# A change to a kernel

A Trainium2 kernel in raw Bass. Each change is traced through the code before it is run; then its result is given, and at the end why.

## The inputs

The reference program's inputs, by name, type and shape:

~~~text
x: float32 [1, 2048, 256]
ctx_1024: float32 [1, 1601, 256]
mask_BxSxS2_ik0: int32 [1, 2048, 1601]
g_xattn: float32 [2]
g_ffn: float32 [2]
L0_xattn_wq: float32 [256, 256]
L0_xattn_bq: float32 [256]
L0_xattn_wk: float32 [256, 256]
L0_xattn_bk: float32 [256]
L0_xattn_wv: float32 [256, 256]
L0_xattn_bv: float32 [256]
L0_xattn_wo: float32 [256, 256]
L0_xattn_bo: float32 [256]
L0_ffn_w1s: float32 [256, 1024]
L0_ffn_w2s: float32 [256, 1024]
L0_ffn_w3s: float32 [1024, 256]
L0_ffn_W1: float32 [8, 256, 1024]
L0_ffn_W2: float32 [8, 256, 1024]
L0_ffn_W3: float32 [8, 1024, 256]
L0_ffn_Wg: float32 [256, 8]
L1_xattn_wq: float32 [256, 256]
L1_xattn_bq: float32 [256]
L1_xattn_wk: float32 [256, 256]
L1_xattn_bk: float32 [256]
L1_xattn_wv: float32 [256, 256]
L1_xattn_bv: float32 [256]
L1_xattn_wo: float32 [256, 256]
L1_xattn_bo: float32 [256]
L1_ffn_W_gate_router: float32 [256, 8]
L1_ffn_expert_bias: float32 [8]
L1_ffn_Wg: float32 [8, 256, 192]
L1_ffn_Wu: float32 [8, 256, 192]
L1_ffn_Wd: float32 [8, 192, 256]
L1_ffn_Wg_s: float32 [256, 192]
L1_ffn_Wu_s: float32 [256, 192]
L1_ffn_Wd_s: float32 [192, 256]
~~~

## The kernel

This version passes the check below. Parts that the changes do not touch are left out, as marked.

~~~python
from contextlib import ExitStack
import concourse.bass as bass
from concourse import mybir
F32 = mybir.dt.float32
BF16 = mybir.dt.bfloat16
I32 = mybir.dt.int32
ALU = mybir.AluOpType
ACT = mybir.ActivationFunctionType
AX = mybir.AxisListType
P = 128
T = 2048
D = 256
S = 1601
H = 16
DK = D // H
DB = D // P
QT = T // P
KT = -(-S // P)
CH = 512
NC = T // CH
HALF = 1024
PART = 3
# ... lines 23 to 32 stand in the diff
def keys_of(kt):
    return min(P, S - kt * P)
def wait(eng, sem, value, apart=False):
    if isinstance(value, int):
        if value > 0:
            eng.wait_ge(sem, value)
    else:
        eng.wait_ge(sem, value)
        if apart:
            eng.nop(nofuse=True)
class Scope:
    used = []
    def __init__(self, nc, ctx, stage):
        self.nc, self.ctx, self.stage = nc, ctx, stage
    def sb(self, name, shape, dt):
        return self.ctx.enter_context(self.nc.sbuf_tensor(f"{self.stage}_{name}", shape, dt))
    def ps(self, name, shape, dt):
        return self.ctx.enter_context(self.nc.psum_tensor(f"{self.stage}_{name}", shape, dt))
    def sem(self, name):
        made = self.ctx.enter_context(self.nc.semaphore(f"{self.stage}_{name}"))
        Scope.used.append(made.num)
        return made
def clear_semaphores(nc):
    numbers = sorted(set(Scope.used))
    Scope.used.clear()
    runs = []
    for n in numbers:
        if runs and runs[-1][1] == n:
            runs[-1][1] = n + 1
        else:
            runs.append([n, n + 1])
    with nc.Block() as block:
        @block.gpsimd
        def _(pool):
            for first, end in runs:
                pool.sem_clear(range(first, end))
def make_constants(nc, io, const):
    with ExitStack() as ctx:
        sc = Scope(nc, ctx, "const")
        filled, made, gates_in, gated = sc.sem("filled"), sc.sem("made"), sc.sem("gates_in"), sc.sem("gated")
        raw = sc.sb("raw_gates", [P, 4], F32)
        block = ctx.enter_context(nc.Block())
        @block.gpsimd
        def _(pool):
            pool.memset(const["ident"][:, :], 0.0).then_inc(filled, 1)
            pool.memset(const["ident_bf"][:, :], 0.0).then_inc(filled, 1)
            for n, m in enumerate((const["ident"], const["ident_bf"])):
                pool.wait_ge(filled, n + 1)
                pool.affine_select(out=m[:, :], in_=m[:, :], compare_op=ALU.not_equal, fill=1.0, base=0,
                                   pattern=[[-1, P]], channel_multiplier=1).then_inc(made, 1)
            pool.memset(const["ones"][:, :], 1.0).then_inc(filled, 1)
            pool.memset(const["earlier"][:, :], 1.0).then_inc(filled, 1)
            pool.wait_ge(filled, 4)
            pool.affine_select(out=const["earlier"][:, :], in_=const["earlier"][:, :], compare_op=ALU.is_gt, fill=0.0,
                               base=0, pattern=[[1, P]], channel_multiplier=-1).then_inc(made, 1)
            pool.wait_ge(made, 3)
            for n in range(const["number"].shape[1]):
                pool.memset(const["number"][:, n:n + 1], float(n)).then_inc(made, 1)
        @block.sync
        def _(sp):
            for n, g in enumerate(("g_xattn", "g_ffn")):
                sp.dma_start(raw[:, 2 * n:2 * n + 2],
                             io[g].rearrange("(a n) -> a n", a=1).broadcast_to([P, 2])).then_inc(gates_in, 16)
        @block.scalar
        def _(act):
            act.wait_ge(gates_in, 32)
            act.activation(const["gates"][:, :], raw[:, :], ACT.Tanh).then_inc(gated, 1)
def prepare_context(nc, io, const, scratch):
    with ExitStack() as ctx:
        sc = Scope(nc, ctx, "ctx")
# ... lines 103 to 119 left out
        turned, copied = sc.sem("turned"), sc.sem("copied")
# ... lines 121 to 125 left out
        block = ctx.enter_context(nc.Block())
        KCH = PIECES
        @block.gpsimd
        def _(pool):
            pool.memset(zeros[:, :, :], 0.0).then_inc(zeroed, 1)
        @block.sync
        def _(sp):
# ... lines 133 to 144 left out
            for l in range(2):
                for part in range(PART):
                    sp.wait_ge(split, 5 * l + (1, 3, 5)[part])
                    for b in range(DB):
                        sp.dma_start(scratch["k"][l, part, b * P:(b + 1) * P, :], k_part[:, part, b]).then_inc(stored, 16)
            sp.wait_ge(v_added, KT)
            for l in range(2):
                sp.dma_start(scratch["v"][l, 0:(KT - 1) * P, :].rearrange("(t p) d -> p t d", p=P),
                             v_out[:, 0:KT - 1, l]).then_inc(stored, 16)
                sp.dma_start(scratch["v"][l, (KT - 1) * P:S, :], v_out[0:keys_of(KT - 1), KT - 1, l]).then_inc(stored, 16)
# ... lines 155 to 159 left out
        def _(pe):
            pe.wait_ge(w_in, 16 * NW)
            for n in range(NW):
                if n >= 2:
                    pe.wait_ge(copied, n - 1)
# ... lines 165 to 168 left out
                last.then_inc(turned, 1)
            pe.wait_ge(b_in, 64)
            last = pe.transpose(bank[2][:, 0:4 * DB], b_nat[:, :], const["ident"][0:4 * DB, 0:4 * DB]).then_inc(turned, 1)
            pe.wait_ge(c_in, 32)
            for kt in range(KT):
                if kt >= 2:
                    pe.wait_ge(c_copied, kt - 1)
                kn = keys_of(kt)
# ... lines 177 to 180 left out
            pe.wait_ge(copied, NW + 1)
            pe.wait_ge(c_copied, KT)
            for n, (l, b, c) in enumerate(k_tiles()):
                if n >= 2:
                    pe.wait_ge(k_copied, n - 1)
                k0, kn = KCH[c]
# ... lines 187 to 190 left out
            for kt in range(KT):
                if kt >= 2:
                    pe.wait_ge(v_added, kt - 1)
                kn = keys_of(kt)
# ... lines 195 to 199 left out
        def _(act):
            act.dma_start(c_nat[:, 0:KT - 1], io["ctx_1024"][0, 0:(KT - 1) * P, :].rearrange("(t p) d -> p t d", p=P))\
                .then_inc(c_in, 16)
            act.dma_start(c_nat[0:keys_of(KT - 1), KT - 1], io["ctx_1024"][0, (KT - 1) * P:S, :]).then_inc(c_in, 16)
            for l in range(2):
                for dst, name in ((bv[:, l], f"L{l}_xattn_bv"), (const["bo"][:, l], f"L{l}_xattn_bo")):
                    act.dma_start(dst, io[name].rearrange("(a n) -> a n", a=1).broadcast_to([P, D])).then_inc(bv_in, 16)
            for n in range(NW):
                l, w = divmod(n, 4)
                dst = (const["wq_t"][:, l], wk_t[:, l], wv_t[:, :, l], const["wo_t"][:, l])[w]
                act.wait_ge(turned, n + 1)
                act.activation(dst, bank[n % 2][:, :].rearrange("p (b d) -> p b d", b=DB), ACT.Copy).then_inc(copied, 1)
            act.wait_ge(turned, NW + 1)
            act.activation(const["bqk"][:, :], bank[2][:, 0:4 * DB], ACT.Copy).then_inc(copied, 1)
            act.wait_ge(copied, NW + 1)
            for n, (l, b, c) in enumerate(k_tiles()):
                k0, kn = KCH[c]
# ... lines 217 to 222 left out
        def _(dve):
            for kt in range(KT):
                kn = keys_of(kt)
# ... lines 226 to 237 left out
            for kt in range(KT):
                kn = keys_of(kt)
                dve.wait_ge(v_ready, kt + 1)
                dve.tensor_tensor(v_out[0:kn, kt].rearrange("p l d -> p (l d)"), bank[6 + kt % 2][0:kn, :],
                                  bv[0:kn].rearrange("p l d -> p (l d)"), ALU.add).then_inc(v_added, 1)
def split_parts(dve, full, rest, parts, split, base):
    dve.tensor_copy(parts[0], full).then_inc(split, 1)
    dve.wait_ge(split, base + 1)
    dve.tensor_tensor(rest, full, parts[0], ALU.subtract).then_inc(split, 1)
    dve.wait_ge(split, base + 2)
    dve.tensor_copy(parts[1], rest).then_inc(split, 1)
    dve.wait_ge(split, base + 3)
# ... lines 250 to 284 stand in the diff
        @block.scalar
        def _(act):
# ... lines 287 to 293 stand in the diff
        sc = Scope(nc, ctx, stage)
        LD = 4
        x_in = sc.sb("x_in", [P, QT, D], F32)
        stats = sc.sb("stats", [P, QT, 6], F32)
        mv = sc.sb("mv", [P, QT, 2], F32)
        var = sc.sb("var", [P, QT], F32)
        std = sc.sb("std", [P, QT], F32)
        inv = sc.sb("inv", [P, QT], F32)
        bank = [sc.ps(f"bank{n}", [P, CH], F32) for n in range(4)]
        landed = [sc.sem(f"landed{n}") for n in range(LD)]
        counted, spread, stable, rooted, inverted = (sc.sem(n) for n in ("counted", "spread", "stable", "rooted", "inverted"))
        scaled, turned = sc.sem("scaled"), sc.sem("turned")
        copied = [sc.sem("copied_dve"), sc.sem("copied_act")]
        block = ctx.enter_context(nc.Block())
# ... lines 308 to 310 left out
        def _(sp):
            for n in range(LD):
                sp.dma_start(x_in[:, n * per:(n + 1) * per], x_tiles[:, n * per:(n + 1) * per]).then_inc(landed[n], 16)
        def copy_out(n, copy, eng):
            eng.wait_ge(turned, n + 1)
            copy(x_nt[:, :, 2 * n * P:2 * (n + 1) * P].rearrange("p b (t q) -> p t b q", t=2),
                 bank[n % 4][:, :].rearrange("p (t b q) -> p t b q", t=2, b=DB)).then_inc(copied[n % 2], 1)
        @block.vector
        def _(dve):
            for t in range(QT):
                if t % per == 0:
                    dve.wait_ge(landed[t // per], 16)
                dve.bn_stats(stats[:, t], x_in[:, t]).then_inc(counted, 1)
            for t in range(QT):
                dve.wait_ge(counted, t + 1)
                dve.bn_aggr(mv[:, t], stats[:, t]).then_inc(spread, 1)
            dve.wait_ge(spread, QT)
            dve.tensor_scalar(var[:, :], mv[:, :, 1], 1e-5, None, ALU.add).then_inc(stable, 1)
            dve.wait_ge(rooted, 1)
            dve.reciprocal(inv[:, :], std[:, :]).then_inc(inverted, 1)
            dve.wait_ge(inverted, 1)
            for t in range(QT):
                dve.tensor_scalar(x_n[:, t], x_in[:, t], mv[:, t, 0:1], inv[:, t:t + 1], ALU.subtract, ALU.mult)\
                    .then_inc(scaled, 1)
            for n in range(0, QT // 2, 2):
                copy_out(n, dve.tensor_copy, dve)
        @block.scalar
        def _(act):
            act.wait_ge(stable, 1)
            act.activation(std[:, :], var[:, :], ACT.Sqrt).then_inc(rooted, 1)
            for n in range(1, QT // 2, 2):
                copy_out(n, lambda o, i: act.activation(o, i, ACT.Copy), act)
        @block.tensor
        def _(pe):
            for n in range(QT // 2):
                if n >= 4:
                    pe.wait_ge(copied[n % 2], (n - 4) // 2 + 1)
                for t in (2 * n, 2 * n + 1):
                    pe.wait_ge(scaled, t + 1)
                    for b in range(DB):
                        last = pe.transpose(bank[n % 4][:, ((t % 2) * DB + b) * P:((t % 2) * DB + b + 1) * P],
                                            x_n[:, t, b * P:(b + 1) * P], const["ident"][:, :])
                last.then_inc(turned, 1)
def project_queries(nc, const, scratch, l, x_nt):
    with ExitStack() as ctx:
        sc = Scope(nc, ctx, f"q{l}")
        full = sc.sb("full", [P, DB, T], F32)
        rest = sc.sb("rest", [P, DB, T], F32)
        part = sc.sb("part", [P, PART, DB, T], BF16)
        bank = [sc.ps(f"bank{n}", [P, CH], F32) for n in range(4)]
        ready, added, split, stored = sc.sem("ready"), sc.sem("added"), sc.sem("split"), sc.sem("stored")
        block = ctx.enter_context(nc.Block())
# ... lines 363 to 365 left out
        def _(pe):
            for n, (b, c) in enumerate(tiles):
                if n >= 4:
                    pe.wait_ge(added, n - 3)
                for db in range(DB):
                    last = pe.matmul(bank[n % 4][:, :], const["wq_t"][:, l, db, b * P:(b + 1) * P],
                                     x_nt[:, db, c * CH:(c + 1) * CH], start=(db == 0), stop=(db == DB - 1))
                last.then_inc(ready, 1)
        @block.vector
        def _(dve):
            for n, (b, c) in enumerate(tiles):
                dve.wait_ge(ready, n + 1)
                dve.tensor_scalar(full[:, b, c * CH:(c + 1) * CH], bank[n % 4][:, :],
                                  const["bqk"][:, 2 * l * DB + b:2 * l * DB + b + 1], scale, ALU.add, ALU.mult)\
                    .then_inc(added, 1)
            for b in range(DB):
                dve.wait_ge(added, NC * (b + 1))
                split_parts(dve, full[:, b], rest[:, b], [part[:, n, b] for n in range(PART)], split, 5 * b)
        @block.sync
        def _(sp):
            for b in range(DB):
                for n in range(PART):
# ... lines 388 to 404 stand in the diff
        inv_sum = sc.sb("inv_sum", [P, RING, NC, NC], F32)
        s_bank = [sc.ps(f"s_bank{n}", [P, HALF], F32) for n in range(2)]
        p_bank = [sc.ps(f"p_bank{n}", [P, CH], F32) for n in range(RING)]
        o_bank = sc.ps("o_bank", [P, CH], F32)
        stack_in = [sc.sem(f"stack_in{n}") for n in range(RING)]
        values_in = sc.sem("values_in")
        tail_zero = sc.sem("tail_zero")
        fixed = sc.sem("fixed")
        v_ready = sc.sem("v_ready")
# ... lines 414 to 423 left out
        block = ctx.enter_context(nc.Block())
        LOADS = 9
        GROUPS_K = [(0, 3), (3, 2), (5, 1)]
        GROUPS_Q = [(0, 0), (1, 0), (2, 0), (3, 1), (4, 1), (5, 2)]
        PER = QT * NP
        cuts = [PER * s // KT for s in range(KT + 1)]
        ENTRIES = PER + 2
        assert ENTRIES % RING == 0
        def entries(mx, tail, fresh):
# ... lines 433 to 439 stand in the diff
        def entries_before(i):
            if isinstance(i, int) and i < 2:
                return PER * i
            return i * ENTRIES - 3 if not isinstance(i, int) or i <= H else H * ENTRIES - 1
        def ring_of(i, n):
            return ((entries_before(i) if isinstance(i, int) else 0) + n) % RING
        def bank_of(i, n):
            return p_bank[ring_of(i, n)]
        def iterations(eng, body):
# ... lines 449 to 457 left out
        def score_step(i, slot, s, tail, fresh):
            if s < LATE:
                return (i - 2, (slot - 2) % RING, KT - LATE + s) if tail else None
            return (i - 1, (slot - 1) % RING, s - LATE) if fresh and s < KT else None
        def pv_step(i, slot, s, tail, fresh):
            if s <= LATE:
                return (i - 2, (slot - 2) % RING, KT - LATE + s - 1) if tail else None
            return (i - 1, (slot - 1) % RING, s - 1 - LATE) if fresh else None
        @block.sync
        def _(sp):
# ... lines 468 to 481 stand in the diff
                    prev = (slot - 1) % RING
                    for n in range(PART):
                        sp.dma_start(q_st[ROWS + n:ROWS + n + 1, prev].rearrange("a (t q) -> a t q", q=P),
                                     m_part[:, prev, n, :]).then_inc(max_in, 16)
                if not isinstance(i, int) or i + 1 < H:
                    if tail:
                        wait(sp, score_ready, (i - 1) * (2 * KT), apart=True)
                    load(i + 1, (slot + 1) % RING)
            def loop_body(i, slot, mx, tail, fresh):
                body(i, slot, mx, tail, fresh)
            for i in range(4):
                body(i, i % RING, True, i >= 2, i >= 1)
            with sp.Fori(4, H - RING, RING) as j:
                for u in range(RING):
                    body(j + u, (4 + u) % RING, True, True, True)
            for i in range(H - RING, H + 1):
# ... lines 498 to 511 stand in the diff
                        wait(pool, pv_done, (i - 2) * KT, apart=True)
                    pool.tensor_copy(v_st[:, slot, :, 0:DK], values[:, :, bass.ds(i * DK, DK)]).then_inc(v_ready, 1)
            iterations(pool, body)
        @block.tensor
        def _(pe):
            pe.wait_ge(fixed, 3)
            def entry(i, slot, what, n):
                wait(pe, entry_done, entries_before(i) + (n - RING + 1))
                bank = bank_of(i, n)
# ... lines 521 to 528 left out
                else:
                    t, c = divmod(what, NP)
                    k0, kn = PIECES[c]
# ... lines 532 to 534 left out
            def scores(h, hs, kt, half):
                kn = keys_of(kt)
                if not isinstance(h, int) or 2 * (KT * h + kt) + half >= 2:
                    wait(pe, exp_done, h * (2 * KT) + (2 * kt + half - 1))
# ... lines 539 to 547 left out
            def times_values(h, hs, kt):
                kn = keys_of(kt)
# ... lines 550 to 553 left out
                wait(pe, exp_done, h * (2 * KT) + (2 * kt + 2))
# ... lines 555 to 559 left out
            def body(i, slot, mx, tail, fresh):
                if mx:
                    wait(pe, stack_in[slot], (i - slot) * (16 * LOADS // RING) + 16 * LOADS)
                listed, _ = entries(mx, tail, fresh)
                for s in range(KT):
                    now, before = score_step(i, slot, s, tail, fresh), pv_step(i, slot, s, tail, fresh)
# ... lines 566 to 583 left out
        def _(act):
            def body(i, slot, mx, tail, fresh):
                sums_at = number_of_sums(not isinstance(i, int) or i <= H, True, True)
                for s in range(KT):
                    now = score_step(i, slot, s, tail, fresh)
                    if now:
                        h, hs, kt = now
                        kn = keys_of(kt)
                        if not isinstance(h, int) or KT * h + kt >= RING:
                            wait(act, pv_done, h * KT + (kt - 2))
                        for half in range(2):
# ... lines 595 to 601 stand in the diff
                        act.activation(o_sb[:, :], o_bank[:, :], ACT.Copy).then_inc(o_copied, 1)
            iterations(act, body)
        @block.vector
        def _(dve):
            def piece(i, slot, what, n):
                t, c = divmod(what, NP)
                k0, kn = PIECES[c]
                dst = piece_max[:, slot, t, c:c + 1]
                wait(dve, entry_ready, entries_before(i) + (n + 1), apart=masked)
                if masked:
# ... lines 612 to 614 left out
                else:
                    dve.tensor_reduce(dst, bank_of(i, n)[:, 0:kn], AX.X, ALU.max).then_inc(entry_done, 1)
            def split_max(i, prev, n):
                wait(dve, entry_ready, entries_before(i) + (n + 1))
                turned = bank_of(i, n)[0:QT, 0:P]
                dve.tensor_scalar(m_part[:, prev, 0], turned, -1.0, None, ALU.mult).then_inc(max_split, 1)
                wait(dve, max_split, (i - 1) * 3 + 1)
                dve.scalar_tensor_tensor(out=m_rest[:, :], in0=turned, scalar=-1.0, in1=m_part[:, prev, 0],
                                         op0=ALU.mult, op1=ALU.subtract).then_inc(max_split, 1)
# ... lines 624 to 628 left out
            def norm(i, slot, n):
                wait(dve, entry_ready, entries_before(i) + (n + 1))
                sums = bank_of(i, n)[:, :].rearrange("p (b c v) -> p b c v", b=NC, v=VW)
                dve.reciprocal(inv_sum[:, slot], sums[:, :, :, DK]).then_inc(inverted, 1)
                wait(dve, inverted, i - 1, apart=True)
                out = attn[:, :, bass.ds((i - 2) * DK, DK)].rearrange("p (c b) d -> p b c d", b=NC)
                dve.tensor_tensor(out, sums[:, :, :, 0:DK], inv_sum[:, slot].unsqueeze(3).to_broadcast([P, NC, NC, DK]),
                                  ALU.mult).then_inc(entry_done, 1)
            def body(i, slot, mx, tail, fresh):
                listed, many = entries(mx, tail, fresh)
                for step in listed:
                    for what, n in step:
                        if what == "maxima":
                            split_max(i, (slot - 1) % RING, n)
                        elif what == "sums":
                            norm(i, slot, n)
                        else:
                            piece(i, slot, what, n)
                if mx:
# ... lines 648 to 653 stand in the diff
        x_in = sc.sb("x_in", [P, QT, D], F32)
        a_t = sc.sb("a_t", [P, DB, T], F32)
        biased = sc.sb("biased", [P, 2, D], F32)
        x_out = sc.sb("x_out", [P, QT, D], F32)
        lost = sc.sb("lost", [P, 3, QT], F32)
        t_bank = [sc.ps(f"t_bank{n}", [P, CH], F32) for n in range(4)]
        y_bank = [sc.ps(f"y_bank{n}", [P, D], F32) for n in range(4)]
        landed, marked, turned = sc.sem("landed"), sc.sem("marked"), sc.sem("turned")
        copied = sc.sem("copied")
        ready, with_bias, added, stored = sc.sem("ready"), sc.sem("with_bias"), sc.sem("added"), sc.sem("stored")
        block = ctx.enter_context(nc.Block())
        last_head = (H - 1) % RING
        @block.sync
        def _(sp):
            sp.dma_start(x_in[:, :, :], x_src.rearrange("(t p) d -> p t d", p=P)).then_inc(landed, 16)
            for n in range(4):
                sp.wait_ge(added, 4 * (n + 1))
                sp.dma_start(x_dst.rearrange("(t p) d -> p t d", p=P)[:, 4 * n:4 * n + 4],
                             x_out[:, 4 * n:4 * n + 4]).then_inc(stored, 16)
            sp.wait_ge(stored, 64)
        @block.tensor
        def _(pe):
            def turn(n):
                if n >= 4:
                    pe.wait_ge(copied, n - 3)
# ... lines 679 to 682 left out
                last.then_inc(turned, 1)
            turn(0)
            for n in range(QT // 2):
                if n + 1 < QT // 2:
                    turn(n + 1)
                pe.wait_ge(copied, n + 1)
# ... lines 689 to 696 left out
        def _(act):
            for n in range(QT // 2):
                act.wait_ge(turned, n + 1)
                act.activation(a_t[:, :, 2 * n * P:2 * (n + 1) * P].rearrange("p b (t q) -> p t b q", t=2),
                               t_bank[n % 4][:, :].rearrange("p (t b q) -> p t b q", t=2, b=DB), ACT.Copy)\
                    .then_inc(copied, 1)
        @block.vector
        def _(dve):
            if l == 0:
# ... lines 706 to 708 left out
                dve.tensor_scalar(lost[:, 1], lost[:, 0], 3.0e38, None, ALU.mult).then_inc(marked, 1)
# ... lines 710 to 714 left out
            dve.wait_ge(landed, 16)
            for t in range(QT):
                dve.wait_ge(ready, t + 1)
                dve.scalar_tensor_tensor(out=biased[:, t % 2], in0=y_bank[t % 4][:, :], scalar=lost[:, 2, t:t + 1],
                                         in1=const["bo"][:, l], op0=ALU.add, op1=ALU.add).then_inc(with_bias, 1)
                dve.wait_ge(with_bias, t + 1)
                dve.scalar_tensor_tensor(out=x_out[:, t], in0=biased[:, t % 2], scalar=const["gates"][:, l:l + 1],
                                         in1=x_in[:, t], op0=ALU.mult, op1=ALU.add).then_inc(added, 1)
class Moe:
    def __init__(self, l):
        self.l = l
        self.F, self.FW = (1024, 128) if l == 0 else (192, 96)
        self.FT = self.F // self.FW
        self.HW = min(CH, self.F)
        self.HV = self.F // self.HW
        self.K = l + 1
        self.NS = (self.K * T + E * (P - 1)) // P
        self.pre = f"L{l}_ffn_"
        self.up = [("w1s", "W1"), ("w2s", "W2")] if l == 0 else [("Wg_s", "Wg"), ("Wu_s", "Wu")]
        self.down = ("w3s", "W3") if l == 0 else ("Wd_s", "Wd")
        self.router = "Wg" if l == 0 else "W_gate_router"
        self.func = ACT.Gelu if l == 0 else ACT.Silu
def route_and_share(nc, io, const, scratch, m, x_nt, x_n, acc, place, weight, slot_expert):
    l, F, FW, FT, NS, K = m.l, m.F, m.FW, m.FT, m.NS, m.K
    with ExitStack() as ctx:
        sc = Scope(nc, ctx, f"share{l}")
# ... lines 741 to 750 left out
        sums = sc.sb("sums", [P, 2, QT, E], F32)
        total = sc.sb("total", [P, QT, E], F32)
# ... lines 753 to 755 left out
        ends = sc.sb("ends", [P, 2, E], F32)
# ... lines 757 to 776 left out
        block = ctx.enter_context(nc.Block())
        tiles = [(c, f) for c in range(NC) for f in range(FT)]
        @block.sync
        def _(sp):
            sp.dma_start(w_rt[:, :, :], io[m.pre + m.router].rearrange("(b p) e -> p b e", p=P)).then_inc(router_in, 16)
            if l == 1:
                sp.dma_start(bias[:, :], io[m.pre + "expert_bias"].rearrange("(a n) -> a n", a=1).broadcast_to([P, E]))\
                    .then_inc(router_in, 16)
            for n in range(2):
                sp.dma_start(w_up[:, n], io[m.pre + m.up[n][0]].rearrange("(b p) f -> p b f", p=P)).then_inc(w_in, 16)
            sp.dma_start(w_dn[:, :, :], io[m.pre + m.down[0]].rearrange("(b p) f -> p b f", p=FW)).then_inc(w_in, 16)
        @block.gpsimd
        def _(pool):
            pool.wait_ge(placed, K)
            for k in range(K):
                for t in range(QT):
                    pool.indirect_dma_start(scratch["sorted"][l][:, :],
                                            bass.IndirectOffsetOnAxis(ap=place[:, k, t:t + 1], axis=0),
                                            x_n[:, t], None).then_inc(scattered, 16)
            pool.wait_ge(scattered, 16 * K * QT)
# ... lines 797 to 831 left out
        def _(act):
            act.wait_ge(logits_ready, 1)
            act.activation(scores[:, :, :], r_bank[:, :, :], ACT.Copy if l == 0 else ACT.Sigmoid).then_inc(logits_act, 1)
            for n, (c, f) in enumerate(tiles):
                act.wait_ge(gate_up[0], n + 1)
                if n >= 2:
                    act.wait_ge(hid_ready, n - 1)
                act.activation(g_act[:, n % 2], a_bank[n % 2][0:FW, :], m.func).then_inc(activated, 1)
        @block.vector
        def _(dve):
# ... lines 842 to 877 left out
            def place_tokens():
                dve.wait_ge(ranked, 1)
                then(dve.tensor_copy(total[:, :, :], c_bank[:, 1]))
                src, now = total[:, :, :], 0
                d = 1
                while d < QT:
# ... lines 884 to 886 left out
                    src, now, d = dst, 1 - now, 2 * d
# ... lines 888 to 926 left out
def run_slots(nc, io, const, scratch, m, slot_expert):
# ... lines 928 to 930 left out
    with ExitStack() as ctx:
        sc = Scope(nc, ctx, f"slots{l}")
# ... lines 933 to 955 left out
        block = ctx.enter_context(nc.Block())
        assert NS % 2 == 1
        first = lambda s, n=1: isinstance(s, int) and s < n
# ... lines 959 to 1133 left out
def collect(nc, const, scratch, m, acc, place, weight, x_src, x_dst):
    l, K = m.l, m.K
    with ExitStack() as ctx:
        sc = Scope(nc, ctx, f"collect{l}")
        back = sc.sb("back", [P, K, QT, D], F32)
        x_in = sc.sb("x_in", [P, QT, D], F32)
        x_landed, summed, final, stored = sc.sem("x_landed"), sc.sem("summed"), sc.sem("final"), sc.sem("stored")
        gathered = const["gathered"][l]
        block = ctx.enter_context(nc.Block())
        @block.gpsimd
        def _(pool):
            for t in range(QT):
                for k in range(K):
                    pool.indirect_dma_start(back[:, k, t], None, scratch["back"][l][:, :],
                                            bass.IndirectOffsetOnAxis(ap=place[:, k, t:t + 1], axis=0))\
                        .then_inc(gathered[t], 16)
            for t in range(QT):
                pool.wait_ge(gathered[t], 16 * K)
        @block.sync
        def _(sp):
            sp.dma_start(x_in[:, :, :], x_src.rearrange("(t p) d -> p t d", p=P)).then_inc(x_landed, 16)
            for n in range(4):
                sp.wait_ge(final, 4 * (n + 1))
                sp.dma_start(x_dst.rearrange("(t p) d -> p t d", p=P)[:, 4 * n:4 * n + 4],
                             acc[:, 4 * n:4 * n + 4]).then_inc(stored, 16)
            sp.wait_ge(stored, 64)
        @block.vector
        def _(dve):
            dve.wait_ge(x_landed, 16)
            for t in range(QT):
                dve.wait_ge(gathered[t], 16 * K)
                for k in range(K):
                    if l == 0:
                        dve.tensor_tensor(acc[:, t], acc[:, t], back[:, k, t], ALU.add).then_inc(summed, 1)
                    else:
                        dve.scalar_tensor_tensor(out=acc[:, t], in0=back[:, k, t], scalar=weight[:, k, t:t + 1],
                                                 in1=acc[:, t], op0=ALU.mult, op1=ALU.add).then_inc(summed, 1)
                    dve.wait_ge(summed, K * t + k + 1)
                dve.scalar_tensor_tensor(out=acc[:, t], in0=acc[:, t], scalar=const["gates"][:, 2 + l:3 + l],
                                         in1=x_in[:, t], op0=ALU.mult, op1=ALU.add).then_inc(final, 1)
def flamingo_kernel(nc, io, out):
    Scope.used.clear()
    scratch = {
        "k": nc.dram_tensor("k_parts", [2, PART, D, S], BF16, kind="Internal").ap(),
        "q": nc.dram_tensor("q_parts", [PART, D, T], BF16, kind="Internal").ap(),
        "v": nc.dram_tensor("v_rows", [2, S, D], F32, kind="Internal").ap(),
        "sorted": [nc.dram_tensor(f"sorted{l}", [Moe(l).NS * P, D], F32, kind="Internal").ap() for l in range(2)],
        "back": [nc.dram_tensor(f"back{l}", [Moe(l).NS * P, D], F32, kind="Internal").ap() for l in range(2)],
# ... lines 1182 to 1184 left out
    with ExitStack() as ctx:
        sc = Scope(nc, ctx, "keep")
        const = {
            "ident": sc.sb("ident", [P, P], F32), "ident_bf": sc.sb("ident_bf", [P, P], BF16),
            "number": sc.sb("number", [P, Moe(1).NS], F32),
            "ones": sc.sb("ones", [P, P], F32),
            "earlier": sc.sb("earlier", [P, P], F32),
            "scattered": [ctx.enter_context(nc.semaphore(f"scattered{l}")) for l in range(2)],
            "gathered": [[ctx.enter_context(nc.semaphore(f"gathered{l}_{t}")) for t in range(QT)] for l in range(2)],
# ... lines 1194 to 1200 left out
        for l in range(2):
            if l:
                clear_semaphores(nc)
            with ExitStack() as part:
                keep = Scope(nc, part, f"keep_q{l}")
                x_nt, x_n = keep.sb("x_nt", [P, DB, T], F32), keep.sb("x_n", [P, QT, D], F32)
                normalise(nc, const, f"norm_q{l}", x_of[2 * l], x_nt, x_n)
                project_queries(nc, const, scratch, l, x_nt)
            with ExitStack() as part:
# ... lines 1210 to 1223 stand in the diff
                m = Moe(l)
                acc = keep.sb("acc", [P, QT, D], F32)
                place, weight = keep.sb("place", [P, m.K, QT], I32), keep.sb("weight", [P, m.K, QT], F32)
                slot_expert = keep.sb("slot_expert", [P, m.NS], I32)
                with ExitStack() as rows:
                    keep_x = Scope(nc, rows, f"keep_x{l}")
                    x_nt, x_n = keep_x.sb("x_nt", [P, DB, T], F32), keep_x.sb("x_n", [P, QT, D], F32)
                    normalise(nc, const, f"norm_f{l}", x_of[2 * l + 1], x_nt, x_n)
                    route_and_share(nc, io, const, scratch, m, x_nt, x_n, acc, place, weight, slot_expert)
# ... lines 1233 to 1239 left out
def kernel(**inputs):
# ... lines 1241 to 1245 left out
    arrays, io = {}, {}
    for name in _INS:
        a = _np.ascontiguousarray(inputs[name])
        arrays[f"in_{name}_dram"] = a
        io[name] = nc.dram_tensor(f"in_{name}_dram", a.shape, _mybir.dt.from_np(a.dtype), kind="ExternalInput").ap()
# ... lines 1251 to 1255 left out
~~~

## The check

Each version is built for the chip and then run in the instruction-level simulator with its race detector on. The run must end, and the outputs must be finite and agree with the reference within bounds. A version can fail by a data race, a semaphore race, a deadlock, NaN or inf, wrong values, a read of memory that it has not written, or a refusal by the build. The simulator fills memory that was never written with NaN and refuses most reads of bytes that still belong to an earlier tile.

## Change 1, to the kernel above

~~~diff
--- before.py
+++ after.py
@@ -23,10 +23,9 @@
 ROWS = 6 * DK
 AUG = ROWS + PART
 PIECES = [(0, 401), (401, 400), (801, 400), (1201, 400)]
-NP = len(PIECES)
 VW = 32
-NEG = -1.0e30
-LATE = 3
+NEG = -float(2 ** 100)
+WINDOW = CH
 E = 8
 RING = 3
 assert sum(n for _, n in PIECES) == S
@@ -250,35 +249,106 @@
     dve.tensor_tensor(rest, rest, parts[1], ALU.subtract).then_inc(split, 1)
     dve.wait_ge(split, base + 4)
     dve.tensor_copy(parts[2], rest).then_inc(split, 1)
-def prepare_mask(nc, io, const, mask_q, mask_k):
+class Keys:
+    def __init__(self, first, size, pieces, late, maxima_at):
+        self.first, self.S, self.pieces = first, size, pieces
+        self.KT = -(-size // P)
+        self.late = late
+        self.maxima_at = maxima_at
+        self.copy_at = min(late + 1, self.KT - 2)
+        self.sums_at = self.copy_at + 1
+        assert sum(n for _, n in pieces) == size and self.KT % RING == 1
+    def keys_of(self, kt):
+        return min(P, self.S - kt * P)
+    def slice(self, k0, size):
+        return slice(k0, k0 + size) if isinstance(self.first, int) else bass.ds(self.first + k0, size)
+def scan_mask(nc, io, const, mask_q, window):
     with ExitStack() as ctx:
-        sc = Scope(nc, ctx, "mask")
-        raw = sc.sb("raw", [P, 2, S], I32)
-        FIRST = 8
-        turn = [sc.ps(f"turn{n}", [P, 2 * FIRST * P], BF16) for n in range(2)]
-        landed = [sc.sem("landed0"), sc.sem("landed1")]
-        made, turned, copied = sc.sem("made"), sc.sem("turned"), sc.sem("copied")
+        sc = Scope(nc, ctx, "scan")
+        RAW = 3
+        raw = sc.sb("raw", [P, RAW, S], I32)
+        ones = sc.sb("ones", [P, 1], BF16)
+        key_int = sc.sb("key_int", [1, S], I32)
+        key = sc.sb("key", [1, S], F32)
+        unseen = sc.sb("unseen", [1, 2, S], F32)
+        junk = sc.sb("junk", [1, 2, S], F32)
+        ends = sc.sb("ends", [1, 4], F32)
+        total = sc.ps("total", [1, 4 * CH], F32)
+        landed = [sc.sem(f"landed{n}") for n in range(RAW)]
+        made, one_made, summed, numbered, stepped = (sc.sem(n) for n in ("made", "one_made", "summed", "numbered", "stepped"))
+        FAR = 4096.0
         block = ctx.enter_context(nc.Block())
-        kl = keys_of(KT - 1)
         @block.sync
         def _(sp):
             for t in range(QT):
-                if t >= 2:
-                    sp.wait_ge(made, t - 1)
-                sp.dma_start(raw[:, t % 2], io["mask_BxSxS2_ik0"][0, t * P:(t + 1) * P, :]).then_inc(landed[t % 2], 16)
+                if t >= RAW:
+                    sp.wait_ge(made, t - RAW + 1)
+                sp.dma_start(raw[:, t % RAW], io["mask_BxSxS2_ik0"][0, t * P:(t + 1) * P, :])\
+                    .then_inc(landed[t % RAW], 16)
+        @block.gpsimd
+        def _(pool):
+            pool.memset(ones[:, :], 1.0).then_inc(one_made, 1)
+            pool.iota(key_int[:, :], pattern=[[1, S]], base=0, channel_multiplier=0).then_inc(numbered, 1)
+            pool.wait_ge(numbered, 1)
+            pool.tensor_copy(key[:, :], key_int[:, :]).then_inc(numbered, 1)
+        @block.tensor
+        def _(pe):
+            pe.wait_ge(one_made, 1)
+            for t in range(QT):
+                pe.wait_ge(made, t + 1)
+                for k0 in range(0, S, CH):
+                    kn = min(CH, S - k0)
+                    last = pe.matmul(total[:, k0:k0 + kn], ones[:, :], mask_q[:, t, k0:k0 + kn], start=(t == 0),
+                                     stop=(t == QT - 1))
+            last.then_inc(summed, 1)
         @block.vector
         def _(dve):
             for t in range(QT):
-                dve.wait_ge(landed[t % 2], 16 * (t // 2 + 1))
-                dve.tensor_scalar(mask_q[:, t], raw[:, t % 2], 0.0, NEG, ALU.is_equal, ALU.mult).then_inc(made, 1)
+                dve.wait_ge(landed[t % RAW], 16 * (t // RAW + 1))
+                dve.tensor_scalar(mask_q[:, t], raw[:, t % RAW], 0.0, NEG, ALU.is_equal, ALU.mult).then_inc(made, 1)
+            dve.wait_ge(summed, 1)
+            dve.wait_ge(numbered, 2)
+            for n in range(2):
+                dve.tensor_scalar(unseen[:, n], total[:, 0:S], NEG * (T - 0.5), (-FAR, FAR)[n], ALU.is_lt, ALU.mult)\
+                    .then_inc(stepped, 1)
+            dve.wait_ge(stepped, 2)
+            dve.tensor_tensor(junk[:, 0], unseen[:, 0], key[:, :], ALU.add).then_inc(stepped, 1)
+            dve.tensor_tensor(junk[:, 1], unseen[:, 1], key[:, :], ALU.add).then_inc(stepped, 1)
+            dve.wait_ge(stepped, 4)
+            dve.tensor_reduce(ends[:, 0:1], junk[:, 1], AX.X, ALU.min).then_inc(stepped, 1)
+            dve.tensor_reduce(ends[:, 1:2], junk[:, 0], AX.X, ALU.max).then_inc(stepped, 1)
+            dve.wait_ge(stepped, 6)
+            dve.tensor_scalar(ends[:, 2:3], ends[:, 0:1], float(S - WINDOW), None, ALU.min).then_inc(stepped, 1)
+            dve.wait_ge(stepped, 7)
+            dve.scalar_tensor_tensor(out=ends[:, 3:4], in0=ends[:, 2:3], scalar=float(WINDOW), in1=ends[:, 1:2],
+                                     op0=ALU.add, op1=ALU.is_gt).then_inc(stepped, 1)
+            dve.wait_ge(stepped, 8)
+            dve.tensor_copy(window[:, :], ends[:, 2:4]).then_inc(stepped, 1)
+def prepare_mask(nc, const, keys, mask_all, mask_q, mask_k):
+    with ExitStack() as ctx:
+        sc = Scope(nc, ctx, f"mask{keys.KT}")
+        KT = keys.KT
+        FIRST = min(8, KT)
+        turn = [sc.ps(f"turn{n}", [P, 2 * FIRST * P], BF16) for n in range(2)]
+        cut, turned, copied = sc.sem("cut"), sc.sem("turned"), sc.sem("copied")
+        block = ctx.enter_context(nc.Block())
+        kl = keys.keys_of(KT - 1)
+        runs = [(p, a, b) for p, a, b in ((P, 0, min(FIRST, KT - 1)), (P, FIRST, KT - 1), (kl, KT - 1, KT)) if a < b]
+        whole = mask_q is mask_all
+        @block.vector
+        def _(dve):
+            if not whole:
+                for t in range(QT):
+                    dve.tensor_copy(mask_q[:, t], mask_all[:, t, keys.slice(0, keys.S)]).then_inc(cut, 1)
         @block.tensor
         def _(pe):
             for t in range(QT):
-                pe.wait_ge(made, t + 1)
+                if not whole:
+                    pe.wait_ge(cut, t + 1)
                 if t >= 2:
-                    pe.wait_ge(copied, 3 * (t - 1))
+                    pe.wait_ge(copied, len(runs) * (t - 1))
                 for kt in range(KT):
-                    kn = keys_of(kt)
+                    kn = keys.keys_of(kt)
                     last = pe.transpose(turn[t % 2][0:kn, kt * P:(kt + 1) * P], mask_q[:, t, kt * P:kt * P + kn],
                                         const["ident_bf"][:, :])
                 last.then_inc(turned, 1)
@@ -287,7 +357,7 @@
             for t in range(QT):
                 act.wait_ge(turned, t + 1)
                 src = turn[t % 2][:, :].rearrange("p (k q) -> p k q", q=P)
-                for p, a, b in ((P, 0, FIRST), (P, FIRST, KT - 1), (kl, KT - 1, KT)):
+                for p, a, b in runs:
                     act.activation(mask_k[0:p, a:b, t * P:(t + 1) * P], src[0:p, a:b], ACT.Copy).then_inc(copied, 1)
 def normalise(nc, const, stage, src, x_nt, x_n):
     with ExitStack() as ctx:
@@ -388,17 +458,19 @@
                     sp.wait_ge(split, 5 * b + (1, 3, 5)[n])
                     sp.dma_start(scratch["q"][n, b * P:(b + 1) * P, :], part[:, n, b]).then_inc(stored, 16)
             sp.wait_ge(stored, 16 * DB * PART)
-def attend(nc, const, scratch, l, attn, row_max, mask_q=None, mask_k=None):
+def attend(nc, const, scratch, l, keys, attn, row_max, mask_q=None, mask_k=None):
     masked = mask_q is not None
+    S, KT, LATE, PIECES, NP, keys_of = keys.S, keys.KT, keys.late, keys.pieces, len(keys.pieces), keys.keys_of
+    tail_rows = S - (KT - 1) * P
     with ExitStack() as ctx:
-        sc = Scope(nc, ctx, f"attend{l}")
+        sc = Scope(nc, ctx, f"attend{l}_{KT}")
         k_st = sc.sb("k_st", [AUG, RING, S], BF16)
         q_st = sc.sb("q_st", [AUG, RING, T], BF16)
         values = sc.sb("values", [P, KT, D], F32)
         v_st = sc.sb("v_st", [P, RING, KT, VW], F32)
         probs = sc.sb("probs", [P, RING, T], F32)
         piece_max = sc.sb("piece_max", [P, RING, QT, NP], F32)
-        junk = sc.sb("junk", [P, RING, 401], BF16)
+        junk = sc.sb("junk", [P, RING, PIECES[0][1]], BF16)
         m_rest = sc.sb("m_rest", [QT, P], F32)
         m_part = sc.sb("m_part", [QT, RING, PART, P], BF16)
         o_sb = sc.sb("o_sb", [P, CH], F32)
@@ -433,7 +505,9 @@
             steps, n = [], 0
             for s in range(KT):
                 now = list(range(cuts[s], cuts[s + 1])) if mx else []
-                now += ["maxima"] * (s == 1 and fresh) + ["sums"] * (s == LATE + 2 and tail)
+                if fresh and s == keys.maxima_at[0]:
+                    now.insert(keys.maxima_at[1] if mx else 0, "maxima")
+                now += ["sums"] * (s == keys.sums_at and tail)
                 steps.append([(what, n + k) for k, what in enumerate(now)])
                 n += len(now)
             return steps, n
@@ -468,14 +542,15 @@
             def load(h, slot):
                 ch = bass.ds(h * DK, DK)
                 for g, n in GROUPS_K:
-                    sp.dma_start(k_st[g * DK:(g + n) * DK, slot], scratch["k"][l, 0:n, ch, :]).then_inc(stack_in[slot], 16)
+                    sp.dma_start(k_st[g * DK:(g + n) * DK, slot], scratch["k"][l, 0:n, ch, keys.slice(0, S)]).then_inc(stack_in[slot], 16)
                 for g, n in GROUPS_Q:
                     sp.dma_start(q_st[g * DK:(g + 1) * DK, slot], scratch["q"][n, ch, :]).then_inc(stack_in[slot], 16)
             load(0, 0)
-            sp.dma_start(values[:, 0:KT - 1], scratch["v"][l, 0:(KT - 1) * P, :].rearrange("(t p) d -> p t d", p=P))\
-                .then_inc(values_in, 16)
-            sp.wait_ge(tail_zero, 1)
-            sp.dma_start(values[0:keys_of(KT - 1), KT - 1], scratch["v"][l, (KT - 1) * P:S, :]).then_inc(values_in, 16)
+            for kt in range(KT):
+                if kt == KT - 1 and tail_rows < P:
+                    sp.wait_ge(tail_zero, 1)
+                sp.dma_start(values[0:keys_of(kt), kt], scratch["v"][l, keys.slice(kt * P, keys_of(kt)), :])\
+                    .then_inc(values_in, 16)
             def body(i, slot, mx, tail, fresh):
                 if fresh:
                     wait(sp, max_split, i * 3)
@@ -498,14 +573,14 @@
                 body(i, i % RING, True, True, True)
         @block.gpsimd
         def _(pool):
-            pool.memset(values[:, KT - 1], 0.0).then_inc(tail_zero, 1)
-            pool.wait_ge(tail_zero, 1)
+            if tail_rows < P:
+                pool.memset(values[:, KT - 1], 0.0).then_inc(tail_zero, 1)
+                pool.wait_ge(tail_zero, 1)
             pool.memset(k_st[ROWS:AUG, :, :], 1.0).then_inc(fixed, 1)
             pool.wait_ge(fixed, 1)
             pool.memset(v_st[:, :, :, DK:DK + 1], 1.0).then_inc(fixed, 1)
             pool.memset(v_st[:, :, :, DK + 1:VW], 0.0).then_inc(fixed, 1)
-            pool.wait_ge(values_in, 32)
-            pool.wait_ge(tail_zero, 1)
+            pool.wait_ge(values_in, 16 * KT)
             def body(i, slot, mx, tail, fresh):
                 if mx:
                     if not isinstance(i, int) or i >= RING:
@@ -595,7 +670,7 @@
                             wait(act, score_ready, h * (2 * KT) + (2 * kt + half + 1))
                             act.activation(probs[0:kn, (kt + hs) % RING, half * HALF:(half + 1) * HALF],
                                            s_bank[half][0:kn, :], ACT.Exp).then_inc(exp_done, 1)
-                    if s == LATE + 1 and tail:
+                    if s == keys.copy_at and tail:
                         wait(act, pv_done, (i - 1) * KT)
                         if not isinstance(i, int) or i >= 3:
                             wait(act, entry_ready, entries_before(i - 1) + sums_at)
@@ -648,6 +723,34 @@
                     wait(dve, entry_done, entries_before(i) + many)
                     dve.tensor_reduce(row_max[:, slot, :], piece_max[:, slot], AX.X, ALU.max).then_inc(max_ready, 1)
             iterations(dve, body)
+def enter_branch(nc):
+    for eng in (nc.sync, nc.gpsimd, nc.tensor, nc.scalar, nc.vector):
+        eng.nop(nofuse=True)
+def attend_masked(nc, io, const, scratch, everything, attn, row_max):
+    with ExitStack() as part:
+        sc = Scope(nc, part, "keep_mask")
+        mask_all = sc.sb("mask_all", [P, QT, S], BF16)
+        window = sc.sb("window", [1, 2], I32)
+        scan_mask(nc, io, const, mask_all, window)
+        start = nc.values_load(window[0:1, 0:1], min_val=0, max_val=S - WINDOW)
+        fits = nc.values_load(window[0:1, 1:2], min_val=0, max_val=1)
+        clear_semaphores(nc)
+        with nc.If(fits == 1):
+            enter_branch(nc)
+            with ExitStack() as masks:
+                keys = Keys(start, WINDOW, [(0, WINDOW)], 2, (0, 2))
+                sm = Scope(nc, masks, "window")
+                mask_q, mask_k = sm.sb("mask_q", [P, QT, keys.S], BF16), sm.sb("mask_k", [P, keys.KT, T], BF16)
+                prepare_mask(nc, const, keys, mask_all, mask_q, mask_k)
+                attend(nc, const, scratch, 0, keys, attn, row_max, mask_q, mask_k)
+        with nc.Else():
+            enter_branch(nc)
+            with ExitStack() as masks:
+                sm = Scope(nc, masks, "everything")
+                mask_k = sm.sb("mask_k", [P, KT, T], BF16)
+                prepare_mask(nc, const, everything, mask_all, mask_all, mask_k)
+                attend(nc, const, scratch, 0, everything, attn, row_max, mask_all, mask_k)
+        clear_semaphores(nc)
 def project_out(nc, const, l, attn, row_max, x_src, x_dst):
     with ExitStack() as ctx:
         sc = Scope(nc, ctx, f"out{l}")
@@ -1210,14 +1313,11 @@
                 sp = Scope(nc, part, f"keep_a{l}")
                 attn = sp.sb("attn", [P, QT, D], F32)
                 row_max = sp.sb("row_max", [P, RING, QT], F32)
-                with ExitStack() as masks:
-                    mask_q = mask_k = None
-                    if l == 0:
-                        sm = Scope(nc, masks, "keep_mask")
-                        mask_q = sm.sb("mask_q", [P, QT, S], BF16)
-                        mask_k = sm.sb("mask_k", [P, KT, T], BF16)
-                        prepare_mask(nc, io, const, mask_q, mask_k)
-                    attend(nc, const, scratch, l, attn, row_max, mask_q, mask_k)
+                everything = Keys(0, S, PIECES, 3, (1, 5))
+                if l == 0:
+                    attend_masked(nc, io, const, scratch, everything, attn, row_max)
+                else:
+                    attend(nc, const, scratch, l, everything, attn, row_max)
                 project_out(nc, const, l, attn, row_max, x_of[2 * l], x_of[2 * l + 1])
             with ExitStack() as part:
                 keep = Scope(nc, part, f"keep_f{l}")
~~~

### Trace

1. The diff, in its order.
- Constants: module `NP` and `LATE` go, `NEG` becomes -2^100, and `WINDOW = 512` is new.
- `Keys`: first key, size, pieces, late, and the step numbers `maxima_at`, `copy_at`, `sums_at`.
- `scan_mask`: `raw` ring of 3, `ones`, `key_int`, `key`, `unseen`, `junk`, `ends`, PSUM `total`, semaphores `landed`, `made`, `one_made`, `summed`, `numbered`, `stepped`.
- `prepare_mask`: optional cut into a smaller `mask_q`, `turn` sized by `FIRST`, `copied` counted by `len(runs)`.
- `attend`: local `S, KT, LATE, PIECES, NP, keys_of`; `junk` width; position of "maxima" and "sums"; sliced key loads; `values` loaded per key tile; conditional `tail_zero`; `copy_at`.
- `attend_masked`: register loads, two clears, If/Else. The caller uses it for layer 0.

2. Is the `raw` ring safe? At t=3, SP waits `made` >= 1, so tile 0 has been consumed. At t=15 it waits 13, so tile 12 (same slot) is consumed. DVE waits `landed[t % RAW]` at 16 for t=0 and 96 for t=15 (15//3+1 = 6). A slot's next DMA starts only after DVE has passed the previous wait, so the counts cannot mix.

3. Are the matmuls into `total` legal? `total` is 4*512 fp32, 8 KiB, four banks. Outputs are 512, 512, 512 and 65 columns, each at a bank start. The four groups are open together, but in different banks. The Trainium skill limits the clearing done by `first_mm` to the output's bank, so `start=(t == 0)` in one does not disturb another. Operands are bf16, with one stationary column. `summed` is on the last matmul, and the skill states that matmuls complete in program order. DVE reads `total[:, 0:S]`, 1601 columns, all written.

4. Is the threshold exact? An unseen key sums to -2048*2^100 = -2^111, inside fp32 range. `NEG * (T - 0.5)` is -2047.5*2^100, exactly representable. A key seen once gives -2047*2^100, which is not less. `unseen[:, 0]` is -4096 or 0 and `unseen[:, 1]` is 4096 or 0. The minimum over `junk[:, 1]` gives the first seen key, and the maximum over `junk[:, 0]` the last. `ends[:, 2]` is min(first, 1089); `ends[:, 3]` is start+512 > last. A mask with no seen key gives 1089 and fits=1, still in bounds. The `stepped` waits 2, 4, 6, 7, 8 follow the increments one for one. `key` is ready at `numbered` 2, and GpSimd waits for its own `iota` before the copy.

5. Who orders `window` before `values_load`? The write increments `stepped` to 9, which nobody awaits. The Block of `scan_mask` ends between them. The unchanged code relies on the same edge: `normalise` writes `x_nt` with `copied` not awaited for its last copies, and `project_queries` reads it in the next Block with PE. The register load follows that edge too.

6. Can the clears meet a live wait? Both sit between Blocks. `Scope.used` holds only semaphores made through `Scope.sem`; the long-lived `scattered` and `gathered` use `nc.semaphore` directly and are untouched. Both branches allocate after the first clear, and the second clear lists all their numbers. Each span between clears is shorter than the old layer-0 span, apart from one extra `attend` and mask set.

7. `prepare_mask`, window: KT=4, FIRST=4, `turn` is 1024 bf16, one bank. The runs are (128,0,3) and (128,3,4), as (128,4,3) is dropped; two copies a tile. PE waits `copied` >= 2(t-1), which frees bank t-2. `cut` reaches t+1 before the transpose of t. The cut starts at an arbitrary bf16 element; the Trainium skill allows an operand to start at any multiple of its element size. Full case: FIRST=8, runs of 8, 4 and 1 tiles, three copies, as before; `mask_all` was finished in an earlier Block.

8. Entry arithmetic, window: PER=16, cuts 0,4,8,12,16, ENTRIES=18, divisible by 3. `entries_before`: 0, 16, then 33 = 2*18-3, which equals 16+17. For i in the loop, 18i-3 is 0 mod 3, agreeing with `ring_of` using 0. Iteration 16 has two entries: 285 to 287 = H*18-1. Full case: `maxima_at=(1,5)` inserts at the end of the five pieces 4..8, the old order; `copy_at` 4 and `sums_at` 5 equal the old LATE+1 and LATE+2.

9. Can the shorter pipeline deadlock? Iteration i, LATE=2: scores at s=0,1 are (i-2, 2..3), at s=2,3 (i-1, 0..1). Products at s=0,1,2 are (i-2, 1..3), at s=3 (i-1, 0). ACT at s=2 finishes exp of (i-1, 0), then waits `pv_done` >= (i-1)*4. PE reaches that with product (i-2, 3), whose exp ACT did at s=1. "sums" is at s=3, after the copy at s=2. "Maxima" is entry 2 at s=0: DVE reduced `row_max` of i-1 at the end of its previous body. SP then sends `m_part` before it waits `score_ready` >= (i-1)*8, so scores of (i-1, 0) at s=2 get their max rows. No ring of waits appears. The definition of `number_of_sums` and the PE step order are left out; for iterations 2..15 the "sums" entry would be index 17, count 18.

10. Ring slots for other data: `probs` uses (kt+hs)%3. Global step 4h+kt is h+kt mod 3, as the `KT % RING == 1` assertion demands. ACT waits `pv_done` >= 4h+kt-2, the product three steps back. `v_st` waits (i-2)*4, heads up to i-3. `load(i + 1)` waits all eight score halves of i-2, the slot's previous owner.

11. The `values` tail: in the window, `tail_rows` is 128, so no memset is needed and every row is loaded. In the full case SP waits `tail_zero` before tile 12 only, and GpSimd zeroed exactly that tile. `values_in` gets 16*KT and is awaited as such. `fixed` still reaches 3. DRAM reads end at start+384+128 <= 1601.

12. One small shape: with NP=1, `tensor_reduce(row_max[:, slot, :], piece_max[:, slot], AX.X, ALU.max)` reduces [128,16,1] to [128,16]. The last axis has size 1 and `row_max` has 16 columns, so as written it is a copy. Whether the builder folds that axis cannot be read from these lines.

13. Space and banks. PSUM in `attend` is 4+3+1 = 8 banks, unchanged. The full branch holds `mask_all` 51232, `mask_k` 53248, `attn` and `row_max` 16576, and listed `attend` tensors 73004 bytes, 194060 in all. The constants add about 12 KiB, for about 206300 against about 208 KiB; some of them are left out. These were all there before; growth is `window`, 8 bytes before any padding. The window branch is smaller, and the scan's buffers, near 58 KB, stand where `mask_k` and the old `raw` stood.

14. Values: masked scores of about -2^100 leave exp at 0, so dropping keys no query sees changes no sum. Other uses of removed `NP` or `LATE` could sit only in lines left out; inside `attend` they are local.

15. No fault was found in the printed lines. The riskiest new access is the register-addressed read of keys and values, bounded by `max_val=S - WINDOW` and backed by the `ends[:, 2:3]` minimum. Remaining doubt lies in the builder's handling of the branch, the size-1 reduction and lines left out. The forecast is that the version passes.

Verdict before the run: it passes the check (chance of passing: 75 in 100).

### Result

The version passed the check.

## Why change 1 passed

A near version failed with a data race:

~~~text
RaceCondition: Single-core race (core 0)
WRITE(attend0_4_values) without proper synchronization with prior op WRITE(attend0_4_values) which is Pool instruction #57, but this WRITE is only synchronized with Pool instructions through #56. The current op is SDMA packets on HWDGE queue of SP (qSPDynamicHW) engines 0,1,2,3,4,5,6,7,8,9,10,11,12,13,14,15 (#84 on engine 0).
Prior Instruction I-1539 :  PL Memset out=[dt.float32@attend0_4_values_set+768:[[1024, 128], [1, 256]]] mode=Const constant=0  update:S[attend0_4_tail_zero]++1
[cut]
~~~

From that version to this one:

~~~diff
--- before.py
+++ after.py
@@ -574,6 +574,7 @@
         @block.gpsimd
         def _(pool):
-            pool.memset(values[:, KT - 1], 0.0).then_inc(tail_zero, 1)
-            pool.wait_ge(tail_zero, 1)
+            if tail_rows < P:
+                pool.memset(values[:, KT - 1], 0.0).then_inc(tail_zero, 1)
+                pool.wait_ge(tail_zero, 1)
             pool.memset(k_st[ROWS:AUG, :, :], 1.0).then_inc(fixed, 1)
             pool.wait_ge(fixed, 1)
@@ -581,5 +582,4 @@
             pool.memset(v_st[:, :, :, DK + 1:VW], 0.0).then_inc(fixed, 1)
             pool.wait_ge(values_in, 16 * KT)
-            pool.wait_ge(tail_zero, 1)
             def body(i, slot, mx, tail, fresh):
                 if mx:
@@ -724,4 +724,7 @@
                     dve.tensor_reduce(row_max[:, slot, :], piece_max[:, slot], AX.X, ALU.max).then_inc(max_ready, 1)
             iterations(dve, body)
+def enter_branch(nc):
+    for eng in (nc.sync, nc.gpsimd, nc.tensor, nc.scalar, nc.vector):
+        eng.nop(nofuse=True)
 def attend_masked(nc, io, const, scratch, everything, attn, row_max):
     with ExitStack() as part:
@@ -732,5 +735,7 @@
         start = nc.values_load(window[0:1, 0:1], min_val=0, max_val=S - WINDOW)
         fits = nc.values_load(window[0:1, 1:2], min_val=0, max_val=1)
+        clear_semaphores(nc)
         with nc.If(fits == 1):
+            enter_branch(nc)
             with ExitStack() as masks:
                 keys = Keys(start, WINDOW, [(0, WINDOW)], 2, (0, 2))
@@ -740,4 +745,5 @@
                 attend(nc, const, scratch, 0, keys, attn, row_max, mask_q, mask_k)
         with nc.Else():
+            enter_branch(nc)
             with ExitStack() as masks:
                 sm = Scope(nc, masks, "everything")
@@ -745,4 +751,5 @@
                 prepare_mask(nc, const, everything, mask_all, mask_all, mask_k)
                 attend(nc, const, scratch, 0, everything, attn, row_max, mask_all, mask_k)
+        clear_semaphores(nc)
 def project_out(nc, const, l, attn, row_max, x_src, x_dst):
     with ExitStack() as ctx:
~~~

In the window branch `WINDOW` is 512, so KT is 4, `tail_rows` is 128 and key tile 3 is full. SP loads that tile with a DMA and waits on `tail_zero` only under `if kt == KT - 1 and tail_rows < P`, which is false here. The passing version puts the same `tail_rows < P` before Pool's `memset(values[:, KT - 1], 0.0)`, so no second writer exists.

The near version kept the memset unconditional. Its message names that write: `attend0_4_values_set+768` is 3 * 256, tile 3, 256 elements, and the SP queue is ordered "only" through Pool #56 while the memset is #57. The rule, that a DMA's write needs proper synchronization with an engine's prior write to the same bytes, comes from the message. Pool's own waits on `tail_zero` and `values_in` order Pool, not SP's write.

Pool's wait for `tail_zero` after `values_in` also goes; kept beside the guarded memset, it would have had no increment in the window branch (not run). In the full branch `tail_rows` is 65: the memset runs, and SP waits for it before tile 12.

The near version also lacked `enter_branch` and two clears. Its message does not concern them, and what they prevent was not run.

On a chip. No chip run of this version is shown, and a pass in the simulator leaves that open.

The trace in hindsight. The forecast was right. Step 11 decided it ("no memset is needed and every row is loaded"), but it did not say that Pool's guard must match SP's, and step 15 ranked the register-addressed read as the riskiest.

Step 14 is false as worded: dropping unseen keys "changes no sum" holds for a query that sees a key. For one that sees none, the maximum is itself about -2^100, so the sum likely falls from about 1601 to 512; the lines adding the mask and most of `lost` are left out.

The other counts agree on recounting. Step 9's `number_of_sums`, step 13's constants and step 14's names rested on left-out lines, step 5 on the end of a Block. The pass settles, for this check, the size-1 reduction, the space and the branch that ran.

To carry over. When a kernel is generalised so that a last tile may be full, check that the zero fill and every wait on it, the wait before the load that overwrites it included, are all under the same condition.
